# A change to a kernel

A Trainium2 kernel in raw Bass. Each change is traced through the code before it is run; then its result is given, and at the end why.

## The inputs

The reference program's inputs, by name, type and shape:

~~~text
x: float32 [128, 64, 1024]
itok_B_8_3872: int32 [128]
L0_cond_log_dt: float32 [64]
L0_cond_C: float32 [64, 64, 2]
L0_cond_log_A_real: float32 [64, 64]
L0_cond_A_imag: float32 [64, 64]
L0_cond_D: float32 [64]
L0_ffn_route_w: float32 [8, 1024]
L0_ffn_A: float32 [8, 16, 1024]
L0_ffn_Bw: float32 [8, 1024, 16]
~~~

## The kernel

This version passes the check below. Parts that the changes do not touch are left out, as marked.

~~~python
import concourse.bass as bass
import numpy as np
from concourse import mybir
from contextlib import ExitStack
F32 = mybir.dt.float32
F32R = mybir.dt.float32r
I32 = mybir.dt.int32
ALU = mybir.AluOpType
ACT = mybir.ActivationFunctionType
AX = mybir.AxisListType
P = 128
ROUND = 12582912.0
TURN = 6.283185
def conv_ffn_kernel(nc, x, lens, log_dt, Cw, log_A_real, A_imag, D, route_w, Aw, Bw, out):
    B, H, L = x.shape
    N = A_imag.shape[1]
    E, R, _ = Aw.shape
# ... lines 18 to 20 left out
    Q = 2 * P
    NS = NE - 1
    NW = ER + E
    HALF = L // 2
    G16 = 16
    G32 = 32
    assert B == P and 2 * N == P and ER == P and HALF == 512 and H % 8 == 0
    ctx = ExitStack()
    with ctx:
        def sb(name, shape, dt=F32):
            return ctx.enter_context(nc.sbuf_tensor(name, shape, dt))
        def bank(name):
            return ctx.enter_context(nc.psum_tensor(name, [P, 512], F32))
        def sem(name):
            return ctx.enter_context(nc.semaphore(name))
        ident = sb("ident", [P, P])
        twin = sb("twin", [P, P])
        grid16 = sb("grid16", [P, G16])
        desc = sb("desc", [P, E])
        quarter = sb("quarter", [P, 1])
        posn = sb("posn", [P, NB])
        lens_i = sb("lens_i", [P, P], I32)
        lens_f = sb("lens_f", [P, P])
# ... lines 44 to 49 stand in the diff
        Wt = sb("Wt", [P, NB, NW])
        Bw_hi = sb("Bw_hi", [P, L], F32R)
        Bw_lo = sb("Bw_lo", [P, L], F32R)
        logs = sb("logs", [H, N + 1])
# ... lines 54 to 64 stand in the diff
        rho16 = sb("rho16", [P, H, G16])
        mag = sb("mag", [P, 2, H, G16])
        coarse = sb("coarse", [P, 2, H, G16])
        fine = sb("fine", [P, 2, H, G16])
        ex = sb("ex", [H, 5, 2 * N])
# ... lines 70 to 78 left out
        err = sb("err", [H, N])
        turns_of = sb("turns_of", [H, 2, N])
        Lm1 = sb("Lm1", [H, 2, N])
        Lre = sb("Lre", [H, N])
        prod = sb("prod", [H, 2, 2, N])
# ... lines 84 to 89 stand in the diff
        er = sb("er", [H, 2 * N])
        sine = sb("sine", [H, 2, N])
        sine_half = sb("sine_half", [H, 2, N])
        cm1 = sb("cm1", [H, 2, N])
        xt = [sb(f"xt{s}", [P, L]) for s in range(4)]
# ... lines 95 to 104 left out
        frac2 = [sb(f"frac2{s}", [P, 2, FIRST, G16]) for s in range(2)]
        fraction = [sb(f"fraction{s}", [P, 2, FIRST, G16]) for s in range(2)]
        wave = [sb(f"wave{s}", [P, 2, FIRST, G16]) for s in range(2)]
        both = sb("both", [P, 2, G16, G16])
        Grev = [sb(f"Grev{s}", [P, Q]) for s in range(2)]
# ... lines 110 to 117 stand in the diff
        Thi = [sb(f"Thi{s}", [P, 2, P], F32R) for s in range(2)]
        Tlo = [sb(f"Tlo{s}", [P, 2, P], F32R) for s in range(2)]
        Sf = [sb(f"Sf{s}", [P, NS * P]) for s in range(2)]
        Shi = [sb(f"Shi{s}", [P, NS * P], F32R) for s in range(2)]
        Slo = [sb(f"Slo{s}", [P, NS * P], F32R) for s in range(2)]
        Y = sb("Y", [P, 2, NE, P])
# ... lines 124 to 130 left out
        kdram = nc.dram_tensor("kdram", [2, P + Q], F32, kind="Internal").ap()
        psX = [bank("psXe"), bank("psXo")]
        psY = [bank("psYe"), bank("psYo")]
        psS = bank("psS")
        psZ = bank("psZ")
        psO = [bank("psO0"), bank("psO1")]
        psB = psO[0][:, :].rearrange("p (j w) -> p j w", j=2)[:, :, 0:P + 1]
        psWh = psZ[:, 384:384 + P]
        rank = psZ[:, 256:256 + E]
# ... lines 140 to 148 left out
        cols_set = sem("cols_set")
        zero_row = sem("zero_row")
        v_set = sem("v_set")
# ... lines 152 to 163 left out
        tabs_turned = sem("tabs_turned")
        tab_done = sem("tab_done")
# ... lines 166 to 176 left out
        k_out = [sem(f"k_out{s}") for s in range(2)]
# ... lines 178 to 185 left out
        wave_done = sem("wave_done")
        weighed = sem("weighed")
        mirrored = sem("mirrored")
        both_done = sem("both_done")
        grev_done = sem("grev_done")
# ... lines 191 to 196 stand in the diff
        bhi_done = sem("bhi_done")
        blo_done = sem("blo_done")
        thi_done = sem("thi_done")
        tlo_done = sem("tlo_done")
# ... lines 201 to 220 left out
        whi_done = sem("whi_done")
        wlo_done = sem("wlo_done")
        up_mm = sem("up_mm")
        added = sem("added")
        block = ctx.enter_context(nc.Block())
        class Head:
            def __init__(self, n):
                self.n = n
                self.half = n // 2
# ... lines 230 to 232 left out
                self.there = 0 <= n < H
        class Part:
            def __init__(self, k, start, stop):
# ... lines 236 to 239 left out
                self.heads = slice(start, stop)
        EDGES = list(range(0, H + 1, FIRST))
        parts = [Part(k, EDGES[k], EDGES[k + 1]) for k in range(len(EDGES) - 1)]
        def part_at(h):
            for part in parts[2:]:
# ... lines 245 to 250 stand in the diff
            heads = slice(start, start + n)
            eng.tensor_tensor(rho16[:, heads, :],
                              tab1[:, RHO, heads].rearrange("p (h a) -> p h a", a=1).to_broadcast([P, n, G16]),
                              grid16[:, :].rearrange("p (a g) -> p a g", a=1).to_broadcast([P, n, G16]),
                              ALU.mult).then_inc(rho_done, 1)
        def weights():
            return [(Wt[:, :, 0:E], psS[:, 0:NB * E].rearrange("p (c w) -> p c w", w=E)),
                    (Wt[:, 0:4, E:NW], psZ[:, :].rearrange("p (c w) -> p c w", w=P)),
                    (Wt[:, 4:8, E:NW], psO[1][:, :].rearrange("p (c w) -> p c w", w=P))]
        def need(eng, s, count):
            if count > 0:
                eng.wait_ge(s, count)
# ... lines 263 to 265 left out
        def col(t, h):
            return t[:, h.n:h.n + 1]
# ... lines 268 to 270 left out
        def _(sp):
            sp.dma_start(logs[:, 0:N], log_A_real).then_inc(in_logs, 16)
            sp.dma_start(A_im[:, :], A_imag).then_inc(in_par, 16)
            sp.dma_start(C_nat[:, :, :], Cw).then_inc(in_par, 16)
            def head_rows(t, h):
                return bass.AP(t.tensor, h.n * L, [[H * L, P], [1, L]])
            def load_x(h):
                need(sp, added, (h.n - 3) * 2)
                sp.dma_start(xt[h.s4][:, :], head_rows(x, h)).then_inc(x_in[h.s4], 16)
# ... lines 280 to 293 stand in the diff
                half = slice(j * 512, (j + 1) * 512)
                sp.dma_start(bass.AP(out.tensor, h.n * L + j * 512, [[H * L, P], [1, 512]]),
                             ost[h.s2][:, half]).then_inc(o_out[h.s2], 16)
            def step(head):
                if head(2).there:
# ... lines 299 to 302 left out
            sp.dma_start(A_nat[:, :], Aw.rearrange("e r d -> (e r) d")).then_inc(in_A, 16)
            sp.dma_start(route_nat[:, :], route_w).then_inc(in_rw, 16)
            sp.dma_start(lens_i[:, :], lens.partition_broadcast(P)).then_inc(in_len, 16)
            sp.wait_ge(zero_row, 2)
            sp.dma_start(Dcol[P - 1:P, :], D.rearrange("(a h) -> a h", a=1)).then_inc(in_D, 16)
            for s in range(2):
                sp.dma_start(kdram[s:s + 1, Q:Q + P], zeros[:, :]).then_inc(pad_done, 16)
            with nc.allow_non_contiguous_dma(reason="expert rows of 16"):
                for e in range(E):
                    sp.dma_start(B_nat[:, :, e * R:(e + 1) * R],
# ... lines 313 to 318 stand in the diff
                skew_kernel(Head(n))
            run_steps(step)
            for j in range(2):
                store_half(Head(H - 1), j)
            for s in range(2):
                sp.wait_ge(o_out[s], 16 * (H // 2 + s))
                sp.wait_ge(k_out[s], 16 * (H // 2))
                sp.wait_ge(t_in[s], 16 * (H // 2))
        @block.gpsimd
        def _(pool):
            pool.memset(zeros[:, :], 0.0).then_inc(zero_row, 1)
            pool.memset(Dcol[:, :], 0.0).then_inc(zero_row, 1)
            pool.memset(ident[:, :], 0.0).then_inc(consts, 1)
# ... lines 332 to 339 left out
            pool.affine_select(out=ident[:, :], in_=ident[:, :], compare_op=ALU.not_equal, fill=1.0,
# ... lines 341 to 355 left out
            pool.tensor_tensor(cprod[:, 1, :, :], C_parts, over(Ai), ALU.mult).then_inc(g_set, 1)
# ... lines 357 to 359 left out
            pool.tensor_tensor(den[:, :], sq[:, 0, :], sq[:, 1, :], ALU.add).then_inc(den_set, 1)
            pool.tensor_tensor(cprod[:, 0, :, :], C_parts, over(ar), ALU.mult).then_inc(g_set, 1)
            pool.wait_ge(g_set, 4)
            pool.tensor_tensor(Craw[:, 0, :], cprod[:, 0, 0, :], cprod[:, 1, 1, :], ALU.subtract).then_inc(g_set, 1)
            pool.tensor_tensor(Craw[:, 1, :], cprod[:, 0, 1, :], cprod[:, 1, 0, :], ALU.add).then_inc(g_set, 1)
# ... lines 365 to 367 left out
            pool.wait_ge(tab_done, 1)
            def angle_steps(part):
                need(pool, turns_done, (part.k - 1) * 4)
                need(pool, frac2_done, (part.k - 1) * 2)
                for t, table in ((step_h, VH), (step_t, V), (step_l, VL)):
                    pool.tensor_tensor(t[part.s2][:, 0:part.n, :],
                                       tab1[:, table, part.heads].rearrange("p (h a) -> p h a", a=1)
# ... lines 375 to 383 left out
            def weigh(part):
                need(pool, wave_done, part.k + 1)
                pool.wait_ge(mag_done, 2 * sum(part.start >= start for start, _ in RHO_PARTS))
                for table, half, size in ((coarse, 0, COARSE), (fine, 0, FINE), (fine, 1, FINE)):
                    pool.tensor_tensor(table[:, half, part.heads, :], wave[part.s2][:, size, 0:part.n, :],
                                       mag[:, size, part.heads, :], ALU.mult).then_inc(weighed, 1)
            def g_table(h):
                need(pool, mirrored, 4 * sum(part.start <= h.n for part in parts))
                need(pool, grev_done, h.n)
                wide = [P, 2, G16, G16]
                pool.tensor_tensor(
                    both[:, :, :, :],
                    coarse[:, :, h.n, :].rearrange("p t (a b) -> p t a b", b=1).to_broadcast(wide),
# ... lines 397 to 407 stand in the diff
                pool.tensor_tensor(Glo[h.s4][:, :], Grev[h.s2][:, ::-1], Ghi[h.s4][:, :].bitcast(F32),
                                   ALU.subtract).then_inc(glo_done, 1)
            def t_lo(h):
                need(pool, thi_done, h.n + 1)
# ... lines 412 to 415 left out
            def x_lo(h):
                need(pool, xeven_done, h.n)
                need(pool, y_mm, (h.n - 1) * 2)
                pool.tensor_tensor(Xlo[h.s2][:, 0, :], xeven[:, :], Xhi[h.s2][:, 0, :].bitcast(F32),
                                   ALU.subtract).then_inc(xlo_even, 1)
            def s_lo(h):
                need(pool, shi_done, h.n + 1)
                need(pool, y_mm, (h.n - 1) * 2)
# ... lines 424 to 429 stand in the diff
                    turn_parts(part_at(head(6)))
                if part_at(head(4)):
                    weigh(part_at(head(4)))
                if head(3).there and not is_head(head(0), 1):
                    g_table(head(3))
                if head(0).there:
                    s_lo(head(0))
                if head(1).there:
                    x_lo(head(1))
                if is_head(head(0), 1):
                    g_lo(head(2))
                if head(1).there:
                    t_lo(head(1))
                if is_head(head(0), 1):
                    g_table(head(3))
                if head(3).there:
# ... lines 446 to 461 left out
            x_lo(first[1])
# ... lines 463 to 466 left out
            g_lo(first[2])
            angle_steps(parts[2])
            run_steps(step)
        @block.scalar
# ... lines 471 to 477 stand in the diff
                need(act, frac1_done, part.k - 1)
                need(act, whole_done, part.k - 1)
                for size, scale in ((COARSE, float(G16)), (FINE, 1.0)):
                    act.activation(turns_h[part.s2][:, size, 0:part.n, :], step_h[part.s2][:, 0:part.n, :], ACT.Identity,
                                   scale=scale, bias=quarter[:, :]).then_inc(turns_done, 1)
                    act.activation(turns_t[part.s2][:, size, 0:part.n, :], step_t[part.s2][:, 0:part.n, :], ACT.Identity,
                                   scale=scale, bias=quarter[:, :]).then_inc(turns_done, 1)
            def sines(part):
                need(act, frac_done, part.k + 1)
                need(act, weighed, (part.k - 1) * 3)
                act.activation(wave[part.s2][:, :, 0:part.n, :], fraction[part.s2][:, :, 0:part.n, :], ACT.Sin,
                               scale=TURN).then_inc(wave_done, 1)
            def magnitudes(k):
                start, n = RHO_PARTS[k]
                heads = slice(start, start + n)
                act.wait_ge(rho_done, k + 1)
                act.activation(mag[:, COARSE, heads, :], rho16[:, heads, :], ACT.Exp,
                               scale=float(G16)).then_inc(mag_done, 1)
                act.activation(mag[:, FINE, heads, :], rho16[:, heads, :], ACT.Exp).then_inc(mag_done, 1)
            def mirror(part):
                need(act, weighed, part.k * 3 + 3)
                top, low = slice(0, N), slice(N, P)
                for table, to, half, fr, scale in ((coarse, low, 1, top, 1.0), (coarse, top, 1, low, -1.0),
                                                   (fine, low, 0, top, 1.0), (fine, top, 1, low, 1.0)):
                    act.activation(table[to, half, part.heads, :], table[fr, half if table is fine else 0, part.heads, :],
                                   ACT.Copy, scale=scale).then_inc(mirrored, 1)
            def g_hi(h):
                need(act, grev_done, h.n + 1)
                need(act, y_mm, (h.n - 3) * 2)
                act.activation(Ghi[h.s4][:, :], Grev[h.s2][:, ::-1], ACT.Copy).then_inc(ghi_done, 1)
            def m_matrix(h):
# ... lines 509 to 522 stand in the diff
                need(act, t_in[h.s2], h.half * 16 + 16)
                need(act, y_mm, (h.n - 1) * 2)
                act.activation(Thi[h.s2][:, :, :].rearrange("p a b -> p (a b)"), Traw[h.s2][:, ::-1],
                               ACT.Copy).then_inc(thi_done, 1)
            def x_hi(h, j):
                need(act, xt_done, h.n * 2 + j + 1)
                need(act, y_mm, (h.n - 1) * 2)
                act.activation(eo(Xhi[h.s2], j), psX[j][:, :], ACT.Copy).then_inc(xhi_done, 1)
            def x_even(h):
                need(act, xlo_even, h.n)
                act.activation(xeven[:, :], psX[0][:, :], ACT.Copy).then_inc(xeven_done, 1)
            def store(h):
                need(act, added, h.n * 2 + 2)
                act.dma_start(bass.AP(out.tensor, h.n * L, [[H * L, P], [1, L]]),
                              ost[h.s2][:, :]).then_inc(o_out[h.s2], 16)
            def first_state(h):
# ... lines 539 to 541 left out
                act.activation(Sf[h.s2][:, 0:P], psS[:, 0:P], ACT.Copy).then_inc(s0_copied, 1)
            def s_hi(h):
                need(act, s_carried, h.n * 2 + 2)
                need(act, y_mm, (h.n - 1) * 2)
                act.activation(Shi[h.s2][:, :], Sf[h.s2][:, :], ACT.Copy).then_inc(shi_done, 1)
            def w_hi(h):
                need(act, wh_turned, h.n + 1)
                need(act, up_mm, (h.n - 1) * 2)
                act.activation(whi[h.s2][:, :], psWh, ACT.Copy).then_inc(whi_done, 1)
# ... lines 551 to 586 stand in the diff
                    magnitudes(2)
                if part_at(head(5)):
                    sines(part_at(head(5)))
            first = [Head(n) for n in range(4)]
            x_hi(first[0], 0)
            act.wait_ge(rho_turned, 1)
            act.activation(tab1[:, RHO, :], psS[:, 0:H], ACT.Copy).then_inc(rho_tab, 1)
# ... lines 594 to 596 left out
            act.wait_ge(tabs_turned, 1)
            act.activation(tab1[:, 0:RHO, :], psY[0][:, 0:RHO * H].rearrange("p (t h) -> p t h", h=H),
                           ACT.Copy).then_inc(tab_done, 1)
            turns(parts[0])
            act.wait_ge(phases_done, 1)
            act.activation(sine[:, :, :], phase[:, :, :], ACT.Sin, scale=TURN).then_inc(sines_done, 1)
            act.activation(sine_half[:, :, :], phase[:, :, :], ACT.Sin, scale=TURN / 2).then_inc(sines_done, 1)
            turns(parts[1])
            act.wait_ge(in_len, 16)
            act.activation(lens_f[:, :], lens_i[:, :], ACT.Copy).then_inc(lens_set, 1)
            sines(parts[0])
            for dst, src in weights():
                act.wait_ge(w_turned, 1)
                act.activation(dst, src, ACT.Copy).then_inc(w_done, 1)
            mirror(parts[0])
            def b_high(j):
                act.wait_ge(b_turned, j + 1)
                act.activation(Bw_hi[:, j * 512:(j + 1) * 512], psY[j][:, :],
# ... lines 615 to 623 stand in the diff
            b_hi(first[0])
            g_hi(first[0])
            m_matrix(first[1])
            first_state(first[0])
            x_hi(first[1], 0)
            x_hi(first[1], 1)
            b_hi(first[1])
            m_matrix(first[2])
            s_hi(first[0])
            x_even(first[1])
            g_hi(first[1])
            t_hi(first[0])
            b_hi(first[2])
# ... lines 637 to 642 stand in the diff
        def _(dve):
            count = [0]
            def link(ins, but=0):
                count[0] += 1
                ins.then_inc(v_set, 1)
                dve.wait_ge(v_set, count[0] - but)
            TS, TT, STT = dve.tensor_scalar, dve.tensor_tensor, dve.scalar_tensor_tensor
            LOG2E, LN2_HI, LN2_LO = 1.4426950408889634, 0.693359375, -2.12194440e-4
            TAYLOR = (1 / 720, 1 / 120, 1 / 24, 1 / 6, 0.5, 1.0)
            def horner(p, r, c):
                return STT(p, p, c, r, ALU.add, ALU.mult)
            v, k, r, p, t = (ex[:, j, 0:N + 1] for j in range(5))
            dve.memset(quarter[0:N, :], -0.25).then_inc(cols_set, 1)
# ... lines 656 to 661 stand in the diff
            link(TS(k, k, ROUND, None, ALU.subtract))
            link(STT(r, k, -LN2_HI, v, ALU.mult, ALU.add))
            link(STT(r, k, -LN2_LO, r, ALU.mult, ALU.add))
            link(TS(p, r, 1.0 / 5040, None, ALU.mult))
            link(horner(p, r, TAYLOR[0]))
            link(horner(p, r, TAYLOR[1]), 1)
            link(TS(t.bitcast(I32), k, 127.0, None, ALU.add), 1)
# ... lines 669 to 672 left out
            STT(exps[:, :], p, 1.0, t, ALU.add, ALU.mult).then_inc(exps_set, 1)
# ... lines 674 to 688 left out
            scales = (1.0, float(Q))
            link(TS(rr[:, N:2 * N], rr[:, 0:N], float(Q), None, ALU.mult), 1)
# ... lines 691 to 693 left out
            link(TS(k, v, LOG2E, ROUND, ALU.mult, ALU.add), 1)
            link(TT(w2[:, :], w[:, :], w1, ALU.subtract), 1)
            link(TS(k, k, ROUND, None, ALU.subtract), 1)
            link(TS(err[:, :], w1, c1, None, ALU.mult), 1)
            link(STT(r, k, -LN2_HI, v, ALU.mult, ALU.add), 1)
            link(dve.tensor_copy(v12[:, :], V0), 1)
            link(STT(r, k, -LN2_LO, r, ALU.mult, ALU.add), 1)
            link(TT(err[:, :], v1, err[:, :], ALU.subtract), 1)
            link(dve.tensor_copy(pack1[:, VH, :, :], over(v1)), 1)
            link(TS(p, r, 1.0 / 5040, None, ALU.mult), 1)
            link(STT(err[:, :], w1, -c2, err[:, :], ALU.mult, ALU.add), 1)
            link(horner(p, r, TAYLOR[0]), 1)
            link(STT(err[:, :], w2[:, :], -c1, err[:, :], ALU.mult, ALU.add), 1)
            link(horner(p, r, TAYLOR[1]), 1)
            link(STT(err[:, :], w2[:, :], -c2, err[:, :], ALU.mult, ALU.add), 1)
            link(horner(p, r, TAYLOR[2]), 1)
            dve.wait_ge(v_set, count[0])
            STT(pack1[:, VL, :, :], over(w1), -c3, over(err[:, :]), ALU.mult, ALU.add).then_inc(pack1_done, 1)
            link(horner(p, r, TAYLOR[3]), 1)
            for j, e in enumerate(scales):
                link(TS(turns_of[:, j, :], V0, e, ROUND, ALU.mult, ALU.add), 1)
# ... lines 715 to 719 left out
            link(TS(t.bitcast(I32), k, 127.0, None, ALU.add), 1)
            dve.wait_ge(pack1_done, 1)
            for j, e in enumerate(scales):
                link(STT(phase[:, j, :], VL0, -e, phase[:, j, :], ALU.mult, ALU.add), 1)
            link(TS(t.bitcast(I32), t.bitcast(I32), 23, None, ALU.logical_shift_left), 1)
            TS(phase[:, :, :], phase[:, :, :], 0.5, -0.5, ALU.min, ALU.max).then_inc(phases_done, 1)
            dve.wait_ge(v_set, count[0])
            link(STT(er[:, :], p, 1.0, t, ALU.add, ALU.mult), 1)
# ... lines 728 to 733 left out
            dve.wait_ge(tab_done, 1)
            def whole_turns(part):
                need(dve, turns_done, part.k * 4 + 4)
                need(dve, frac1_done, part.k - 1)
                dve.tensor_scalar(whole[part.s2][:, :, 0:part.n, :], turns_t[part.s2][:, :, 0:part.n, :], ROUND, ROUND,
                                  ALU.add, ALU.subtract).then_inc(whole_done, 1)
            def fractions(part):
                need(dve, frac1_done, part.k + 1)
                need(dve, frac_done, part.k - 1)
                for size, scale in ((COARSE, float(G16)), (FINE, 1.0)):
                    dve.scalar_tensor_tensor(frac2[part.s2][:, size, 0:part.n, :], step_l[part.s2][:, 0:part.n, :], scale,
                                             frac1[part.s2][:, size, 0:part.n, :], ALU.mult, ALU.add).then_inc(frac2_done, 1)
# ... lines 746 to 750 left out
            def x_lo(h):
                need(dve, xhi_done, h.n * 2 + 2)
                need(dve, y_mm, (h.n - 1) * 2)
                dve.tensor_tensor(eo(Xlo[h.s2], 1), psX[1][:, :], eo(Xhi[h.s2], 1).bitcast(F32),
                                  ALU.subtract).then_inc(xlo_odd, 1)
# ... lines 756 to 759 left out
            def largest(h):
                need(dve, z_mm, h.n + 1)
                need(dve, gate_done, h.n)
                dve.reduce_max(top[:, :], psZ[:, 0:E], axis=AX.X).then_inc(top_done, 1)
            def first_largest(h):
                need(dve, top_done, h.n + 1)
                dve.scalar_tensor_tensor(rank, psZ[:, 0:E], top[:, :], desc[:, :],
                                         ALU.is_equal, ALU.mult).then_inc(rank_done, 1)
            def first_best(h):
                need(dve, rank_done, h.n + 1)
                dve.reduce_max(best[:, :], rank, axis=AX.X).then_inc(best_done, 1)
# ... lines 771 to 775 left out
            def gated(h):
                need(dve, gate_done, h.n + 1)
                need(dve, wh_turned, h.n)
                dve.tensor_tensor(wh[:, :].rearrange("p (e r) -> p e r", r=R),
                                  psZ[:, E:NW].rearrange("p (e r) -> p e r", r=R),
                                  gate[:, :].rearrange("p (e a) -> p e a", a=1)
                                  .to_broadcast([P, E, R]), ALU.mult).then_inc(wh_done, 1)
            def carry(h):
                need(dve, s0_copied, h.n + 1)
                for j in range(NS - 1):
                    need(dve, s_carried, h.n * 2 + j)
                    old, new = slice(j * P, (j + 1) * P), slice((j + 1) * P, (j + 2) * P)
                    for to, fr in ((slice(0, N), slice(N, P)), (slice(N, P), slice(0, N))):
                        dve.scalar_tensor_tensor(psS[to, new], Sf[h.s2][fr, old],
                                                 tab2[fr, BR, h.n:h.n + 1], psS[to, new],
                                                 ALU.mult, ALU.add).then_inc(brought_done, 1)
                    need(dve, brought_done, h.n * 4 + j * 2 + 2)
# ... lines 793 to 799 stand in the diff
            def b_lo(h):
                need(dve, bhi_done, h.n + 1)
                need(dve, s_mm, h.n - 1)
                dve.tensor_tensor(Blo[h.s2][:, :, :], psB[:, :, 0:P], Bhi[h.s2][:, :, :].bitcast(F32),
# ... lines 804 to 815 left out
            def add(h, j):
                need(dve, up_mm, h.n * 2 + j + 1)
                need(dve, x_in[h.s4], h.quarter * 16 + 16)
                need(dve, o_out[h.s2], h.half * 16)
                half = slice(j * 512, (j + 1) * 512)
                dve.tensor_tensor(ost[h.s2][:, half], psO[j][:, :], xt[h.s4][:, half],
                                  ALU.add).then_inc(added, 1)
# ... lines 823 to 836 stand in the diff
                if is_head(head(-1), H - 1):
                    add(head(-2), 0)
                if head(-1).there:
                    w_lo(head(-1))
                if is_head(head(-1), H - 1):
                    add(head(-2), 1)
                if head(0).there:
                    cut(head(0), 0)
                    cut(head(0), 1)
                if head(-1).there and not is_head(head(0), H - 1):
                    add(head(-1), 0)
                    add(head(-1), 1)
                if is_head(head(0), 1):
                    exponents(dve, *RHO_PARTS[1])
                if is_head(head(0), 4):
# ... lines 852 to 859 left out
            dve.wait_ge(v_set, count[0])
            dve.wait_ge(sines_done, 2)
            link(TT(Lm1[:, 1, :], e1, sine[:, 0, :], ALU.mult), 1)
            link(STT(cm1[:, :, :], sine_half[:, :, :], -2.0, sine_half[:, :, :], ALU.mult, ALU.mult), 1)
            fractions(parts[0])
            dve.wait_ge(v_set, count[0])
            link(TT(em1[:, :], e1, cm1[:, 0, :], ALU.mult), 1)
            clamp(parts[0])
            dve.wait_ge(v_set, count[0])
            link(STT(Lm1[:, 0, :], e1, -1.0, em1[:, :], ALU.add, ALU.add))
            link(STT(pack2[:, LR, :, :], over(cm1[:, 1, :]), 1.0, over(e256), ALU.add, ALU.mult), 1)
            dve.wait_ge(ca_set, 1)
            link(TT(prod[:, 1, :, :], CA[:, :, :], over(Lm1[:, 1, :]), ALU.mult), 1)
            link(TT(prod[:, 0, :, :], CA[:, :, :], over(Lm1[:, 0, :]), ALU.mult), 1)
            link(TS(Lre[:, :], Lm1[:, 0, :], 1.0, None, ALU.add), 1)
            link(TT(pack2[:, CK, 0, :], prod[:, 0, 0, :], prod[:, 1, 1, :], ALU.subtract), 1)
            link(TT(pack2[:, CK, 1, :], prod[:, 0, 1, :], prod[:, 1, 0, :], ALU.add), 1)
            link(TT(pack2[:, BR, 0, :], sine[:, 1, :], e256, ALU.mult), 1)
            link(STT(pack2[:, BR, 1, :], sine[:, 1, :], -1.0, e256, ALU.mult, ALU.mult), 1)
            link(TT(cprod[:, 0, :, :], pack2[:, CK, :, :], over(Lre[:, :]), ALU.mult), 1)
# ... lines 880 to 886 stand in the diff
                for c in range(NE):
# ... lines 888 to 899 stand in the diff
                   Bw_hi[:, j * 512:(j + 1) * 512].bitcast(F32), ALU.subtract).then_inc(blo_set, 1)
            carry(first[0])
            x_lo(first[1])
            turn_k(first[1])
# ... lines 904 to 914 left out
        def _(pe):
            def three(dst, pairs, first, last):
                n = 3 * len(pairs)
                i = 0
                for (ah, al), (bh, bl) in pairs:
                    for a, b in ((ah, bh), (ah, bl), (al, bh)):
                        mm = pe.matmul(dst, a, b, start=first and i == 0, stop=last and i == n - 1,
                                       skip_group_check=True)
                        i += 1
                return mm
            def turn_x(h, j):
                need(pe, x_in[h.s4], h.quarter * 16 + 16)
                if is_head(h, 1) and j == 0:
# ... lines 928 to 930 left out
                for c in range(NE):
                    at = (2 * c + j) * P
                    last = pe.transpose(psX[j][:, c * P:(c + 1) * P], xt[h.s4][:, at:at + P], ident[:, :])
                last.then_inc(xt_done, 1)
            def project(h):
# ... lines 936 to 941 stand in the diff
                        last = pe.matmul(psZ[:, 0:NW], Y[:, j, c, :], Wt[:, 2 * c + j, :],
                                         start=(j == 0 and c == 0), stop=(j == 1 and c == NE - 1),
                                         skip_group_check=True)
                last.then_inc(z_mm, 1)
            def bring(h):
# ... lines 947 to 952 left out
                w = NS * P
                three(psS[:, 0:w],
                      [((Bhi[h.s2][:, j, :], Blo[h.s2][:, j, :]), (Xhi[h.s2][:, j, 0:w], Xlo[h.s2][:, j, 0:w]))
                       for j in range(2)], True, True).then_inc(s_mm, 1)
# ... lines 957 to 967 stand in the diff
                need(pe, tlo_done, h.n + 1)
                T = [(Thi[h.s2][:, j, :], Tlo[h.s2][:, j, :]) for j in range(2)]
                X = [(Xhi[h.s2][:, j, :], Xlo[h.s2][:, j, :]) for j in range(2)]
                need(pe, y_masked, h.n * 2 - 1 + j)
                products = [(T[0], X[j])] + [(T[1], X[0])] * j
                if is_head(h, 0):
# ... lines 974 to 976 left out
            def from_states(h):
# ... lines 978 to 980 left out
                for j in range(2):
                    G = tuple(g[h.s4][:, j * P:(j + 1) * P] for g in (Ghi, Glo))
                    S = (Shi[h.s2][:, :], Slo[h.s2][:, :])
                    if is_head(h, 0):
# ... lines 985 to 987 left out
            def turn_wh(h):
                need(pe, wh_done, h.n + 1)
                need(pe, wlo_done, h.n)
                pe.transpose(psWh, wh[:, :], ident[:, :]).then_inc(wh_turned, 1)
            def up(h, ahead):
                need(pe, whi_done, h.n + 1)
                need(pe, wlo_done, h.n + 1)
                if ahead.there:
                    need(pe, blo_done, ahead.n + 1)
                for j in range(2):
                    need(pe, added, h.n * 2 - 1 + j)
                    half = slice(j * 512, (j + 1) * 512)
                    three(psO[j][:, :], [((whi[h.s2][:, :], wlo[h.s2][:, :]),
                                          (Bw_hi[:, half], Bw_lo[:, half]))],
                          True, True).then_inc(up_mm, 1)
            def step(head):
                if head(0).there:
                    bring(head(0))
# ... lines 1006 to 1015 stand in the diff
                if head(0).there:
                    turn_wh(head(-1))
                    from_states(head(0))
                if is_head(head(-1), H - 1):
                    up(head(-2), head(2))
# ... lines 1021 to 1029 stand in the diff
                for _ in range(n):
                    pe.matmul(bank_[:, 0:P], ident[:, :], ident[:, :], start=True, stop=True, skip_group_check=True)
            first = [Head(n) for n in range(3)]
            pe.wait_ge(consts, 9)
            turn_x(first[0], 0)
            pe.wait_ge(rho_packed, 1)
            turn_tables(pack1, [RHO], psS).then_inc(rho_turned, 1)
            turn_x(first[0], 1)
            pe.wait_ge(pack1_done, 1)
            turn_tables(pack1, [V, VH, VL], psY[0]).then_inc(tabs_turned, 1)
            pe.wait_ge(in_A, 16)
            for c in range(NB):
                cols = slice((c % 4) * P, (c % 4 + 1) * P)
                pe.transpose((psO[1] if c // 4 else psZ)[:, cols], A_nat[:, c * P:(c + 1) * P], ident[:, :])
            pe.wait_ge(in_rw, 16)
            pe.wait_ge(rho_tab, 1)
            for c in range(NB):
                last = pe.transpose(psS[:, c * E:(c + 1) * E], route_nat[:, c * P:(c + 1) * P],
                                    ident[0:E, 0:E])
            last.then_inc(w_turned, 1)
            pe.wait_ge(in_B, 16 * E)
            pe.wait_ge(tab_done, 1)
            for c in range(NB):
                cols = slice((c % 4) * P, (c % 4 + 1) * P)
                last = pe.transpose(psY[c // 4][:, cols], B_nat[:, c, :], ident[:, :])
                if c % 4 == 3:
                    last.then_inc(b_turned, 1)
# ... lines 1057 to 1075 stand in the diff
            from_states(first[0])
            within(first[0], 0)
            within(first[0], 1)
            run_steps(step)
# ... lines 1080 to 1097 left out
~~~

## The check

Each version is built for the chip and then run in the instruction-level simulator with its race detector on. The run must end, and the outputs must be finite and agree with the reference within bounds. A version can fail by a data race, a semaphore race, a deadlock, NaN or inf, wrong values, a read of memory that it has not written, or a refusal by the build. The simulator fills memory that was never written with NaN and refuses most reads of bytes that still belong to an earlier tile.

## Change 1, to the kernel above

~~~diff
--- before.py
+++ after.py
@@ -44,6 +44,7 @@
         mask = sb("mask", [P, 2, NE, P])
         zeros = sb("zeros", [1, P])
         Dcol = sb("Dcol", [P, H])
+        D_nat = sb("D_nat", [H, 1])
         route_nat = sb("route_nat", [E, L])
         A_nat = sb("A_nat", [P, L])
         B_nat = sb("B_nat", [P, NB, ER])
@@ -54,11 +55,16 @@
         A_im = sb("A_im", [H, N])
         C_nat = sb("C_nat", [H, N, 2])
         V, VH, VL, RHO = range(4)
-        LR, M0, M1, BR, CK = range(5)
+        LR, BR, CK = range(3)
+        M0, M1, MA, MB, K0 = range(5)
         pack1 = sb("pack1", [H, 4, 2, N])
-        pack2 = sb("pack2", [H, 5, 2, N])
+        pack2 = sb("pack2", [H, 3, 2, N])
+        packm = sb("packm", [H, 2, 2, N])
+        pack0 = sb("pack0", [H, 2 * N])
         tab1 = sb("tab1", [P, 4, H])
-        tab2 = sb("tab2", [P, 5, H])
+        tab2 = sb("tab2", [P, 3, H])
+        tabm = sb("tabm", [P, 5, H])
+        MX_HEADS = 4
         FIRST = 4
         RHO_PARTS = [(0, 2 * FIRST), (2 * FIRST, 4 * FIRST), (6 * FIRST, H - 6 * FIRST)]
         COARSE, FINE = range(2)
@@ -84,6 +90,7 @@
         cprod = sb("cprod", [H, 2, 2, N])
         Craw = sb("Craw", [H, 2, N])
         CA = sb("CA", [H, 2, N])
+        ksum = sb("ksum", [H, 1])
         warm = sb("warm", [P, 1])
         phase = sb("phase", [H, 2, N])
         rr = sb("rr", [H, 2 * N])
@@ -110,8 +117,12 @@
         Ghi = [sb(f"Ghi{s}", [P, Q], F32R) for s in range(4)]
         Glo = [sb(f"Glo{s}", [P, Q], F32R) for s in range(4)]
         Mx = [sb(f"Mx{s}", [P, P + 1]) for s in range(2)]
-        kcol = [sb(f"kcol{s}", [P, 2, G32]) for s in range(2)]
-        krow = [sb(f"krow{s}", [P, 2, G32]) for s in range(2)]
+        same = sb("same", [P, Q])
+        cross = sb("cross", [P, Q])
+        Wg = [sb(f"Wg{s}", [P, Q]) for s in range(2)]
+        scrap = sb("scrap", [P, 2, N])
+        kcol = [sb(f"kcol{s}", [P, 3, G32]) for s in range(2)]
+        krow = [sb(f"krow{s}", [P, 3, G32]) for s in range(2)]
         Bhi = [sb(f"Bhi{s}", [P, 2, P], F32R) for s in range(2)]
         Blo = [sb(f"Blo{s}", [P, 2, P], F32R) for s in range(2)]
         Traw = [sb(f"Traw{s}", [P, Q]) for s in range(2)]
@@ -191,6 +202,11 @@
         ghi_done = sem("ghi_done")
         glo_done = sem("glo_done")
         mx_done = sem("mx_done")
+        same_done = sem("same_done")
+        crossed = sem("crossed")
+        wg_done = sem("wg_done")
+        k0_set = sem("k0_set")
+        in_Dn = sem("in_Dn")
         b_mm = sem("b_mm")
         kcol_done = sem("kcol_done")
         k_turned = sem("k_turned")
@@ -245,6 +261,12 @@
                 if part.start == h.n:
                     return part
             return None
+        def with_matrix(h):
+            return h.n < MX_HEADS
+        def weighed_before(h):
+            return max(h.n - MX_HEADS, 0)
+        def numbers_before(h):
+            return h.n * 2 + weighed_before(h)
         def is_head(h, *numbers):
             return h.n in numbers
         def exponents(eng, start, n):
@@ -280,14 +302,15 @@
             def write_kernel(h):
                 need(sp, k_turned, h.n + 1)
                 need(sp, t_in[h.s2], h.half * 16)
-                sp.dma_start(bass.AP(kdram.tensor, h.s2 * (P + Q), [[G32, P // G32], [P, 2], [1, G32]]),
-                             krow[h.s2][0:P:G32, :, :]).then_inc(k_out[h.s2], 16)
+                cols = 2 if with_matrix(h) else 3
+                sp.dma_start(bass.AP(kdram.tensor, h.s2 * (P + Q), [[G32, P // G32], [P, cols], [1, G32]]),
+                             krow[h.s2][0:P:G32, 0:cols, :]).then_inc(k_out[h.s2], 16)
             def skew_kernel(h):
                 need(sp, thi_done, h.n - 1)
                 need(sp, tlo_done, h.n - 1)
                 need(sp, k_out[h.s2], h.half * 16 + 16)
                 sp.dma_start(Traw[h.s2][:, :],
-                             bass.AP(kdram.tensor, h.s2 * (P + Q), [[1, P], [1, Q]])
+                             bass.AP(kdram.tensor, h.s2 * (P + Q) + (0 if with_matrix(h) else 1), [[1, P], [1, Q]])
                              ).then_inc(t_in[h.s2], 16)
             def store_half(h, j):
                 need(sp, added, h.n * 2 + j + 1)
@@ -313,6 +336,8 @@
                                  Bw[e].rearrange("(j p) r -> p j r", p=P)).then_inc(in_B, 16)
             load_x(Head(1))
             load_x(Head(2))
+            with nc.allow_non_contiguous_dma(reason="64 numbers"):
+                sp.dma_start(D_nat[:, :], D.rearrange("(h a) -> h a", a=1)).then_inc(in_Dn, 16)
             sp.wait_ge(pad_done, 32)
             for n in range(3):
                 write_kernel(Head(n))
@@ -397,11 +422,18 @@
                     fine[:, :, h.n, :].rearrange("p t (a b) -> p t a b", a=1).to_broadcast(wide),
                     ALU.mult).then_inc(both_done, 1)
                 need(pool, both_done, h.n + 1)
-                need(pool, b_mm, h.n - 1)
+                need(pool, b_mm, min(h.n - 1, MX_HEADS))
+                need(pool, crossed, (h.n - 1 - MX_HEADS) * 2)
+                need(pool, same_done, h.n - 1 - MX_HEADS)
                 need(pool, ghi_done, h.n - 1)
                 need(pool, glo_done, h.n - 1)
                 pool.tensor_tensor(Grev[h.s2][:, :], both[:, 0, :, :].rearrange("p a b -> p (a b)"),
                                    both[:, 1, :, :].rearrange("p a b -> p (a b)"), ALU.add).then_inc(grev_done, 1)
+            def w_table(h):
+                need(pool, crossed, weighed_before(h) * 2 + 2)
+                need(pool, same_done, weighed_before(h) + 1)
+                need(pool, b_mm, h.n - 1)
+                pool.tensor_tensor(Wg[h.s2][:, :], same[:, :], cross[:, :], ALU.add).then_inc(wg_done, 1)
             def g_lo(h):
                 need(pool, ghi_done, h.n + 1)
                 need(pool, y_mm, (h.n - 3) * 2)
@@ -424,6 +456,8 @@
                 pool.tensor_tensor(Slo[h.s2][:, :], Sf[h.s2][:, :], Shi[h.s2][:, :].bitcast(F32),
                                    ALU.subtract).then_inc(slo_done, 1)
             def step(head):
+                if head(2).there and not with_matrix(head(2)):
+                    w_table(head(2))
                 if part_at(head(8)):
                     angle_steps(part_at(head(8)))
                 if part_at(head(6)):
@@ -471,7 +505,7 @@
         def _(act):
             with nc.allow_non_contiguous_dma(reason="64 numbers"):
                 act.dma_start(logs[:, N:N + 1], log_dt.rearrange("(h a) -> h a", a=1)).then_inc(in_logs, 16)
-            act.wait_ge(cols_set, 4)
+            act.wait_ge(cols_set, 5)
             act.activation(warm[:, :], quarter[:, :], ACT.Exp)
             def turns(part):
                 need(act, steps_done, part.k * 3 + 3)
@@ -509,14 +543,34 @@
                 need(act, b_mm, h.n - 1)
                 for j, table in enumerate((M0, M1)):
                     act.activation(Mx[h.s2][:, j * N:(j + 1) * N], twin[:, j * N:(j + 1) * N], ACT.Copy,
-                                   scale=col(tab2[:, table, :], h)).then_inc(mx_done, 1)
+                                   scale=col(tabm[:, table, :], h)).then_inc(mx_done, 1)
                 act.activation(Mx[h.s2][:, P:P + 1], col(tab2[:, CK, :], h), ACT.Copy).then_inc(mx_done, 1)
+            def cross_parts(h):
+                need(act, grev_done, h.n + 1)
+                need(act, wg_done, weighed_before(h))
+                need(act, tab_done, 8)
+                for to, fr in ((slice(0, N), slice(N, P)), (slice(N, P), slice(0, N))):
+                    act.activation(cross[to, :], Grev[h.s2][fr, :], ACT.Copy,
+                                   scale=tabm[fr, MB, h.n:h.n + 1]).then_inc(crossed, 1)
+                act.activation(same[:, :], Grev[h.s2][:, :], ACT.Copy,
+                               scale=col(tabm[:, MA, :], h)).then_inc(same_done, 1)
+            def matrix_numbers(h):
+                act.activation(kcol[h.s2][:, 0, 0:1], psB[:, 0, P:P + 1], ACT.Copy).then_inc(kcol_done, 1)
+                act.activation(kcol[h.s2][:, 1, 0:1], psB[:, 1, P:P + 1], ACT.Identity,
+                               bias=Dcol[:, h.n:h.n + 1]).then_inc(kcol_done, 1)
+            def table_numbers(h):
+                need(act, kcol_done, numbers_before(h))
+                for j in range(2):
+                    act.activation(scrap[:, j, :], psB[:, j, 0:N], ACT.Copy,
+                                   accum_out=kcol[h.s2][:, j, 0:1]).then_inc(kcol_done, 1)
+                act.activation(kcol[h.s2][:, 2, 0:1], col(tabm[:, K0, :], h), ACT.Copy).then_inc(kcol_done, 1)
             def b_hi(h):
                 need(act, b_mm, h.n + 1)
                 need(act, k_turned, h.n - 1)
-                act.activation(kcol[h.s2][:, 0, 0:1], psB[:, 0, P:P + 1], ACT.Copy).then_inc(kcol_done, 1)
-                act.activation(kcol[h.s2][:, 1, 0:1], psB[:, 1, P:P + 1], ACT.Identity,
-                               bias=Dcol[:, h.n:h.n + 1]).then_inc(kcol_done, 1)
+                if with_matrix(h):
+                    matrix_numbers(h)
+                else:
+                    table_numbers(h)
                 need(act, s_mm, h.n - 1)
                 act.activation(Bhi[h.s2][:, :, :], psB[:, :, 0:P], ACT.Copy).then_inc(bhi_done, 1)
             def t_hi(h):
@@ -551,36 +605,35 @@
             def step(head):
                 if is_head(head(-1), H - 1):
                     w_hi(head(-1))
+                if head(2).there and not with_matrix(head(2)):
+                    cross_parts(head(2))
+                if is_head(head(-1), H - 1):
+                    w_hi(head(-1))
                 if head(-2).there:
                     store(head(-2))
                 if head(0).there:
                     first_state(head(0))
-                if head(3).there:
-                    m_matrix(head(3))
                 if head(1).there:
                     x_hi(head(1), 0)
                     x_hi(head(1), 1)
+                    x_even(head(1))
+                if head(0).there:
+                    s_hi(head(0))
                 if head(2).there:
                     b_hi(head(2))
+                if head(1).there:
+                    t_hi(head(1))
                 if head(0).there:
-                    s_hi(head(0))
-                if head(1).there:
-                    x_even(head(1))
-                    t_hi(head(1))
+                    w_hi(head(-1))
                 if is_head(head(0), 1):
-                    w_hi(head(-1))
                     mirror(parts[1])
                     g_hi(head(2))
-                elif head(3).there:
-                    g_hi(head(3))
                 if part_at(head(7)):
                     turns(part_at(head(7)))
+                if head(3).there:
+                    g_hi(head(3))
                 if part_at(head(4)):
                     mirror(part_at(head(4)))
-                if is_head(head(0), 1):
-                    g_hi(head(3))
-                elif head(0).there:
-                    w_hi(head(-1))
                 if is_head(head(0), 2):
                     magnitudes(1)
                 if is_head(head(0), 6):
@@ -615,9 +668,11 @@
                                ACT.Copy).then_inc(bhi_set, 1)
             b_high(0)
             act.wait_ge(tabs_turned, 2)
-            act.activation(tab2[:, :, :], psS[:, 0:5 * H].rearrange("p (t h) -> p t h", h=H),
+            act.activation(tab2[:, :, :], psS[:, 0:3 * H].rearrange("p (t h) -> p t h", h=H),
                            ACT.Copy).then_inc(tab_done, 1)
-            act.wait_ge(tab_done, 2)
+            act.activation(tabm[:, 0:MA, :], psS[:, 3 * H:5 * H].rearrange("p (t h) -> p t h", h=H),
+                           ACT.Copy).then_inc(tab_done, 1)
+            act.wait_ge(tab_done, 3)
             m_matrix(first[0])
             b_high(1)
             act.wait_ge(in_D, 16)
@@ -637,6 +692,11 @@
             sines(parts[1])
             g_hi(first[2])
             m_matrix(first[3])
+            for to, half, fr in ((MA, slice(0, N), M0), (MA, slice(N, P), M1),
+                                 (MB, slice(0, N), M1), (MB, slice(N, P), M0)):
+                act.activation(tabm[half, to, :], tabm[half, fr, :], ACT.Copy).then_inc(tab_done, 1)
+            act.wait_ge(tabs_turned, 3)
+            act.activation(tabm[:, K0, :], psZ[:, 0:H], ACT.Copy).then_inc(tab_done, 1)
             t_hi(first[1])
             run_steps(step)
         @block.vector
@@ -656,6 +716,7 @@
             dve.memset(quarter[N:P, :], 0.0).then_inc(cols_set, 1)
             for s in range(2):
                 dve.memset(kcol[s][:, :, :], 0.0).then_inc(cols_set, 1)
+            dve.memset(pack0[:, :], 0.0).then_inc(cols_set, 1)
             dve.wait_ge(in_logs, 32)
             link(TS(v, logs[:, :], 88.0, -87.0, ALU.min, ALU.max))
             link(TS(k, v, LOG2E, ROUND, ALU.mult, ALU.add))
@@ -793,7 +854,7 @@
                     dve.scalar_tensor_tensor(Sf[h.s2][:, new], Sf[h.s2][:, old], col(tab2[:, LR, :], h),
                                              psS[:, new], ALU.mult, ALU.add).then_inc(s_carried, 1)
             def turn_k(h):
-                need(dve, kcol_done, h.n * 2 + 2)
+                need(dve, kcol_done, numbers_before(h) + (2 if with_matrix(h) else 3))
                 need(dve, k_out[h.s2], h.half * 16)
                 dve.transpose(krow[h.s2][:, :, :].rearrange("p j w -> p (j w)"),
                               kcol[h.s2][:, :, :].rearrange("p j w -> p (j w)")).then_inc(k_turned, 1)
@@ -823,14 +884,14 @@
             def step(head):
                 if head(0).there:
                     carry(head(0))
-                if head(1).there:
-                    x_lo(head(1))
                 if head(-1).there:
                     largest(head(-1))
                     first_largest(head(-1))
                     first_best(head(-1))
                     gates(head(-1))
                     gated(head(-1))
+                if head(1).there:
+                    x_lo(head(1))
                 if head(2).there:
                     turn_k(head(2))
                     b_lo(head(2))
@@ -880,7 +941,7 @@
             link(TT(cprod[:, 1, :, :], pack2[:, CK, :, :], over(Lm1[:, 1, :]), ALU.mult))
             for table, half, a, b, op in ((M0, 0, (0, 0), (1, 1), ALU.subtract), (M1, 0, (0, 1), (1, 0), ALU.add),
                                           (M0, 1, (0, 1), (1, 0), ALU.add), (M1, 1, (1, 1), (0, 0), ALU.subtract)):
-                TT(pack2[:, table, half, :], cprod[:, a[0], a[1], :], cprod[:, b[0], b[1], :],
+                TT(packm[:, table, half, :], cprod[:, a[0], a[1], :], cprod[:, b[0], b[1], :],
                    op).then_inc(pack2_done, 1)
             def masks(j):
                 dve.wait_ge(lens_laid, 1)
@@ -888,12 +949,17 @@
                     TS(mask[:, j, c, :], psO[1][:, 0:P], posn[:, 2 * c + j:2 * c + j + 1], None,
                        ALU.is_gt).then_inc(mask_done, 1)
             whole_turns(parts[1])
+            dve.wait_ge(in_Dn, 16)
+            dve.wait_ge(v_set, count[0])
+            dve.reduce_sum(ksum[:, :], pack2[:, CK, 0, :], axis=AX.X).then_inc(k0_set, 1)
             x_lo(first[0])
+            dve.wait_ge(k0_set, 1)
+            TT(pack0[:, 0:1], ksum[:, :], D_nat[:, :], ALU.add).then_inc(k0_set, 1)
             x_lo_even(first[0])
             masks(0)
             turn_k(first[0])
             b_lo(first[0])
-            dve.wait_ge(tab_done, 2)
+            dve.wait_ge(tab_done, 3)
             for j in range(2):
                 dve.wait_ge(bhi_set, j + 1)
                 TT(Bw_lo[:, j * 512:(j + 1) * 512], psY[j][:, :],
@@ -936,6 +1002,7 @@
                 need(pe, wlo_done, h.n)
                 if is_head(h, 0):
                     pe.wait_ge(w_done, 3)
+                    pe.wait_ge(tab_done, 8)
                 for j in range(2):
                     need(pe, y_masked, h.n * 2 + j + 1)
                     for c in range(NE):
@@ -957,11 +1024,16 @@
             def inputs(h):
                 need(pe, added, (h.n - 3) * 2 - 1)
                 need(pe, blo_done, h.n)
-                need(pe, mx_done, h.n * 3 + 3)
-                need(pe, grev_done, h.n + 1)
-                for j in range(2):
-                    last = pe.matmul(psB[:, j, :], Grev[h.s2][:, j * P:(j + 1) * P],
-                                     Mx[h.s2][:, :], start=True, stop=True, skip_group_check=True)
+                if with_matrix(h):
+                    need(pe, mx_done, h.n * 3 + 3)
+                    need(pe, grev_done, h.n + 1)
+                    for j in range(2):
+                        last = pe.matmul(psB[:, j, :], Grev[h.s2][:, j * P:(j + 1) * P],
+                                         Mx[h.s2][:, :], start=True, stop=True, skip_group_check=True)
+                else:
+                    need(pe, wg_done, weighed_before(h) + 1)
+                    for j in range(2):
+                        last = pe.transpose(psB[:, j, 0:P], Wg[h.s2][:, j * P:(j + 1) * P], ident[:, :])
                 last.then_inc(b_mm, 1)
             def within(h, j):
                 need(pe, thi_done, h.n + 1)
@@ -1006,10 +1078,10 @@
                 if head(1).there:
                     turn_x(head(1), 0)
                     turn_x(head(1), 1)
+                if head(-1).there:
+                    project(head(-1))
                 if head(2).there:
                     inputs(head(2))
-                if head(-1).there:
-                    project(head(-1))
                 if head(0).there:
                     within(head(0), 0)
                     within(head(0), 1)
@@ -1021,9 +1093,9 @@
                     turn_wh(head(-1))
                 if head(-1).there and not is_head(head(0), H - 1):
                     up(head(-1), head(2))
-            def turn_tables(pack, tables, bank_):
+            def turn_tables(pack, tables, bank_, at=0):
                 for i, t in enumerate(tables):
-                    last = pe.transpose(bank_[:, i * H:(i + 1) * H],
+                    last = pe.transpose(bank_[:, (at + i) * H:(at + i + 1) * H],
                                         pack[:, t, :, :].rearrange("h a n -> h (a n)"), ident[0:H, 0:H])
                 return last
             def keep_busy(bank_, n):
@@ -1057,19 +1129,22 @@
             keep_busy(psO[0], 6)
             pe.wait_ge(pack2_done, 4)
             pe.wait_ge(w_done, 1)
-            turn_tables(pack2, [LR, M0, M1, BR, CK], psS).then_inc(tabs_turned, 1)
+            turn_tables(pack2, [LR, BR, CK], psS)
+            turn_tables(packm, [M0, M1], psS, 3).then_inc(tabs_turned, 1)
             pe.wait_ge(w_done, 3)
             pe.wait_ge(lens_set, 1)
             pe.matmul(psO[1][:, 0:P], ident[:, :], lens_f[:, :], start=True, stop=True,
                       skip_group_check=True).then_inc(lens_laid, 1)
             keep_busy(psO[0], 2)
             inputs(first[0])
-            pe.wait_ge(tab_done, 2)
+            pe.wait_ge(tab_done, 3)
             keep_busy(psS, 3)
             bring(first[0])
             turn_x(first[1], 0)
             turn_x(first[1], 1)
             inputs(first[1])
+            pe.wait_ge(k0_set, 2)
+            pe.transpose(psZ[:, 0:H], pack0[:, :], ident[0:H, 0:H]).then_inc(tabs_turned, 1)
             pe.wait_ge(blo_set, 2)
             keep_busy(psY[0], 8)
             inputs(first[2])
~~~

### Trace

1. Hunks in order.
- New SBUF tensors `D_nat`, `packm`, `pack0`, `tabm`, `ksum`, `same`, `cross`, `Wg[2]`, `scrap`; `pack2`/`tab2` shrink to 3 tables; `kcol`/`krow` grow to 3 columns; `MX_HEADS = 4`.
- New semaphores `same_done`, `crossed`, `wg_done`, `k0_set`, `in_Dn`; counting helpers.
- SP: `write_kernel` sends 3 columns for heads ≥ 4; `skew_kernel` shifts by 1; `D_nat` is loaded.
- Pool: `g_table` waits change; new `w_table`, first in `step`.
- ACT: `cols_set` 5; `m_matrix` reads `tabm`; new `cross_parts`, `table_numbers`; `step` reordered, with a second `w_hi(head(-1))` block; the prologue fills `tabm` and counts `tab_done` to 8.
- DVE: `pack0` memset, `turn_k` count, `x_lo` moved later, `packm` written, `ksum`/`pack0` built.
- PE: `project` waits `tab_done` 8; `inputs` transposes `Wg` for heads ≥ 4; `project` before `inputs`; `pack0` transposed into `psZ[:, 0:H]`.

2. Step numbering. `run_steps` is left out. The prologue runs PE `from_states(first[0])`, `inputs(first[2])` and ACT `m_matrix(first[3])`. So the first step has head(0) = 1 and brings `inputs(3)`, and heads 0 to 3 are the matrix heads. H = 64, from "64 numbers". The guards `is_head(head(-1), H - 1)` give a last step with head(0) = 64.

3. The doubled `w_hi`. ACT `step` now begins:
`if is_head(head(-1), H - 1): w_hi(head(-1))`, then `cross_parts`, then the same two lines again.
At step 64, head(2) = 66 is not there, so `cross_parts` is skipped. ACT issues two adjacent `act.activation(whi[h.s2][:, :], psWh, ACT.Copy).then_inc(whi_done, 1)` for h = 63.
Count of `whi_done`: steps 1 to 63 run `if head(0).there: w_hi(head(-1))` for heads 0 to 62, giving 63. Step 64 adds two: 64, then 65.
What orders the second copy after the first? Its waits are `need(act, wh_turned, 64)` and `need(act, up_mm, 124)`, both already met by the first copy. No wait on `whi_done` lies between them. The Trainium skill, ScalarE page, says back-to-back ACTIVATEs overlap, so this is a write-after-write on `whi[1]` with no semaphore between.
What orders the second copy against the readers? PE `up(63)` has `need(pe, whi_done, h.n + 1)` = 64, which the first copy meets. The second write of `whi[1]` is covered only by 65, which PE never waits for directly. `up` also waits `wlo_done` 64. The body of `w_lo` is left out; `whi_done` can have reached only 64 in the passing version, so no wait there can ask for 65. PE's matmuls read `whi[1]` while ACT may still be rewriting it. The values are equal, but the accesses are unordered. The second copy also reads `psZ` while DVE's `w_lo(63)` is free to start. This is a data race on every schedule, at the end of the run.

4. Earlier faults: `tab_done`. Increments: `tab1` 1, `tab2` 2, `tabm[:, 0:MA]` 3, four `MA`/`MB` copies 4 to 7, `K0` 8. The waits on 3 and 8 match. PE overwrites `psS` by `keep_busy(psS, 3)` only after `pe.wait_ge(tab_done, 3)`. All increments come from ACT alone. Layout: `psS` holds 3·64 + 2·64 = 320 columns, and `3 * H:5 * H` matches `at=3`.

5. The `pack0` path. `ksum` reads `pack2[:, CK, 0]` after `dve.wait_ge(v_set, count[0])`. `pack0[:, 0:1]` follows `k0_set` 1 and `in_Dn` 16. The memset of `pack0` and this write are separated by many `link` waits on later DVE work. PE waits `k0_set` 2, then writes `psZ[:, 0:64]`. The earlier ACT read of `psZ` in `weights()` is closed by `pe.wait_ge(w_done, 3)` above it. ACT reads after `tabs_turned` 3 (increments: `pack1`, `packm`, `pack0`). `project(0)` overwrites only after `tab_done` 8. `tabm[:, K0]` thus holds the number on partition 0 and zeros elsewhere.

6. Is there a prologue cycle? DVE's new `in_Dn` wait needs SP past `load_x(Head(2))`, whose `need` count is negative. ACT's wait on `tabs_turned` 3 needs PE past `inputs(first[1])` and `k0_set` 2. These rest on `m_matrix(1)`, `x_lo(0)` and `x_hi(0)`, all earlier on their engines. No cycle.

7. `same`, `cross`, `Wg`. Head 4: `cross_parts` waits `grev_done` 5, `wg_done` 0; `w_table` waits `crossed` 2, `same_done` 1, `b_mm` 3; `inputs` waits `wg_done` 1. Head 10: `wg_done` 6 frees `same`; `crossed` 14, `same_done` 7; `b_mm` 9 means `inputs(8)` has read `Wg[0]`. Head 63: `crossed` 120, `wg_done` 60, both reached. Reuse of `Grev`: `g_table(6)` waits `crossed` 2 and `same_done` 1, which are head 4's reads; `g_table(5)` waits `b_mm` 4, `inputs(3)`. Each slot is released by the right reader.

8. `kcol_done`. Heads 0 to 3 give 8. Head 4: `numbers_before` = 8, `turn_k` waits 11. Head 5: 10 + 1 = 11, waits 14. The counts agree. The two `scrap` writes are disjoint, and reuse is behind `need(act, kcol_done, numbers_before(h))`. `psB` is overwritten after `blo_done` h.n, and `b_lo` waits `bhi_done`, raised after the ACT reads.

9. `kdram`. With 3 columns the last element is 3·32 + 2·128 + 31 = 383 < 384. The skew reads 1 + 127 + 255 = 383, in bounds. Column 2 replaces the zero pad with K0 at index 256 and zeros after it, written under `t_in` as before. The DVE transpose covers [128, 96], a multiple of 32. Whether the new algebra equals the reference is not settled by these lines alone.

10. Steady-state order, step n. ACT `cross_parts(n+2)` needs `g_table(n+2)` from Pool step n−1. Pool `w_table` follows, then PE `inputs(n+2)`, then ACT `b_hi(n+2)`. Before it ACT runs `s_hi(n)`, needing DVE `carry(n)`, which is first on DVE. ACT `w_hi(n−1)` needs `turn_wh`, after `within(n)`, whose `t_hi(n)` came in step n−1. Pool `g_table(n+3)` needs `mirror`, issued a step earlier; at step 1 `mirror(parts[1])` follows `w_hi(0)`, and Pool's `s_lo`, `x_lo`, `t_lo` come before `g_table(4)`. `g_lo(3)` at step 1 needs `g_hi(3)`, moved from `g_hi(head(2))`, which follows `w_hi(0)`. That needs PE past `within(1)`, whose printed waits are `thi_done` 2, `tlo_done` 2 and `y_masked`; the prologue source of `t_lo(1)` is left out. No printed wait closes a cycle.

11. `x_even` now follows `x_hi(·, 1)` directly and reads `psX[0]`; DVE's `x_lo` reads `psX[1]`, another bank. The waits of `turn_x` that free `psX` are left out.

12. Weighing. The new tables, counts and bounds close on printed lines. Build refusal of `accum_out` or the cross-partition scale, and wrong values, remain possible but are not shown. The one fault certain on every schedule is step 3: the second `w_hi(63)` writes `whi[1]` with nothing ordering it against the first copy or against `up(63)`. The forecast is a data race at the last head.

Verdict before the run: it fails with a data race (chance of passing: 10 in 100).

### Result

The version failed with a data race.

~~~text
RaceCondition: Single-core race (core 0)
WRITE(whi1) without proper synchronization with prior op WRITE(whi1) which is Activation instruction #1187, but this WRITE is only synchronized with Activation instructions through #1186.
Prior Instruction I-5316 : ACT Activation wait:S[up_mm]>=124 out=[dt.float32r@whi1_set:[[128, 128], [1, 128]]] in=[dt.float32@psZ_set+384:[[512, 128], [1, 128]], 0, 1, 0] func=ActivationFunctionType.Copy  update:S[whi_done]++1
Current Instruction I-5319 : ACT Activation wait:S[up_mm]>=124 out=[dt.float32r@whi1_set:[[128, 128], [1, 128]]] in=[dt.float32@psZ_set+384:[[512, 128], [1, 128]], 0, 1, 0] func=ActivationFunctionType.Copy  update:S[whi_done]++1
~~~

## Trying a fix

Step 3 found it: I-5316 and I-5319 are the two `w_hi(head(-1))` calls for head 63, both waiting `up_mm` 124 and writing `whi1`; the second is synchronized only through #1186, not #1187. The repair here is to leave one copy per head.

~~~diff
--- before.py
+++ after.py
@@ -608,6 +608,4 @@
                 if head(2).there and not with_matrix(head(2)):
                     cross_parts(head(2))
-                if is_head(head(-1), H - 1):
-                    w_hi(head(-1))
                 if head(-2).there:
                     store(head(-2))
~~~

With the second block gone, `whi_done` ends at 64, the count that `up(63)` waits for, and `whi[1]` has one write for head 63. `cross_parts` is absent in that step, so keeping the first block delays nothing. No wait needs 65. The remaining risk is a later race or wrong values from the new tables, hidden because the run stopped here; the message came at the last head, so most waits have already been exercised. Chance of passing: 91 in 100.

The patched version passed the check.

The run confirms that one call of `w_hi` for head 63 is enough and that no second fault was hidden behind it. The patch cures the fault for the check: a redundant write is gone, no wait was added, and the change gives up nothing it set out to do, since `cross_parts` is absent in that step. The patched version was not run on a chip.

## Why change 1 failed

The rule that decides the case is the checker's, as the message shows: a ScalarE write must be synchronised with the prior ScalarE write of the same bytes, even though both are on one engine. The second `w_hi(63)` waits only for counts of `wh_turned` and `up_mm` that the first copy had already waited for, so nothing orders it after that copy. Before the change, consecutive writes of one `whi` slot were two heads apart. `need(act, up_mm, (h.n - 1) * 2)` ordered them through `up` of head n−2, which had itself waited on `whi_done` for the earlier copy.

On a chip. This kernel was not run on a chip.

The trace in hindsight. Step 3 decided it. Its second pair, PE `up(63)` reading `whi[1]` against the repeated copy, is not the one reported; it goes away with the deleted lines. Step 10 is false in "`g_hi(3)`, moved from `g_hi(head(2))`": at step 1 head(2) is 3, so `g_hi(head(2))` is that call, and it stands there unmoved. Steps 2, 3, 10 and 11 rested partly on left-out lines (`run_steps`, `w_lo`, the prologue `t_lo`, the waits of `turn_x`). The pass of the patched version settles, for the check, the open doubts on `accum_out`, the cross-partition scale, the algebra and deadlock.

To carry over, for the check. When a per-step schedule is reordered, list each call that a guard for the first or last trip lets through and check that no writer runs twice for one head without a wait that orders the second write after the first. Here the repeated call finds its waits already met and adds an extra increment to its semaphore.
